# A change to a kernel

A Trainium2 kernel in Tile. Each change is traced through the code before it is run; then its result is given, and at the end why.

## The inputs

From the reference program:

~~~python
kernel_name = 'mk_seq_postln_d1_jaxref_r4_66ff6c'
~~~

The reference program's inputs, by name, type and shape:

~~~text
L0_attn_hidden_states: float32 [1, 2048, 512]
L0_attn_w_qa: float32 [384, 512]
L0_attn_q_a_ln_w: float32 [384]
L0_attn_w_qb: float32 [3072, 384]
L0_attn_w_kva: float32 [192, 512]
L0_attn_kv_a_ln_w: float32 [128]
L0_attn_w_kvb: float32 [4096, 128]
L0_attn_w_o: float32 [512, 2048]
L0_ffn_weight: float32 [512, 512]
L0_ffn_scale_weight: float32 [512]
L0_ffn_bias: float32 [512]
~~~

## The kernel

This version passes the check below.

~~~python
import math
from contextlib import ExitStack
import concourse.bass as bass
import concourse.tile as tile
from concourse import mybir
from concourse._compat import with_exitstack
from concourse.masks import make_identity
F16 = mybir.dt.float16
BF16 = mybir.dt.bfloat16
F32 = mybir.dt.float32
F32R = mybir.dt.float32r
AF = mybir.ActivationFunctionType
ALU = mybir.AluOpType
AX = mybir.AxisListType
PSUM = bass.MemoryType.PSUM
DRAM = bass.MemoryType.DRAM
P = 128
S = 2048
HID = 512
H = 16
LT = 3
KT = 4
NB = 4
QB = 512
NPAIR = H // 2
SM_SCALE = 192 ** -0.5
V_UP = 1024.0
P_UP = 16384.0
NEG = -1.0e30
def chunks(nk):
    if nk <= 512:
        return [[(0, max(nk, 256))]]
    if nk <= 1024:
        return [[(0, nk // 2), (nk // 2, nk // 2)]]
    if nk == 1152:
        return [[(0, 384), (384, 384)], [(768, 384)]]
    r = nk - 1024
    if r <= 512:
        return [[(0, 512), (512, 512)], [(1024, r)]]
    return [[(0, 512), (512, 512)], [(1024, r // 2), (1024 + r // 2, r // 2)]]
@with_exitstack
def mla_block(ctx: ExitStack, tc: tile.TileContext, a, out):
    nc = tc.nc
    dram = ctx.enter_context(tc.tile_pool(name="dram", bufs=1, space=DRAM))
    const = ctx.enter_context(tc.tile_pool(name="const", bufs=1))
    small = ctx.enter_context(tc.tile_pool(name="small", bufs=6))
    def move(queue, dst, src):
        queue.dma_start(dst.bitcast(F32), src.bitcast(F32))
    def split(ps, h, l, scale=None):
        if scale is None:
            nc.scalar.activation(h, ps, AF.Copy)
            nc.vector.tensor_tensor(l, ps, h.bitcast(F32), ALU.subtract)
        else:
            nc.scalar.activation(h, ps, AF.Copy, scale=scale)
            nc.vector.scalar_tensor_tensor(l, ps, scale, h.bitcast(F32), ALU.mult, ALU.subtract)
    cq_d = [dram.tile([P, 2, LT, QB], F32R, name=f"cq_d{b}") for b in range(NB)]
    wq_d = [dram.tile([P, 2, LT, 512], F32R, name=f"wq_d{g}") for g in range(4)]
    wpe_d = [dram.tile([P, 2, LT, 256], F32R, name=f"wpe_d{g}") for g in range(4)]
    wvo_d = [dram.tile([P, 2, 2, HID], F32R, name=f"wvo_d{p}") for p in range(NPAIR)]
    pe_d = [dram.tile([2, 2, P, QB], F32R, name=f"pe_d{g}") for g in range(2)]
    ot_d = [[dram.tile([P, 4, 256], F32, name=f"ot_d{b}_{p}") for p in range(NPAIR)] for b in range(NB)]
    ident = const.tile([P, P], F32, name="ident")
    make_identity(nc, ident)
    identb = const.tile([P, P], BF16, name="identb")
    nc.vector.tensor_copy(identb, ident)
    maskb = const.tile([P, P], BF16, name="maskb")
    nc.gpsimd.dma_start(maskb, a["mask"])
    ones = const.tile([P, 1], F32, name="ones")
    nhalf = const.tile([P, 4], F32, name="nhalf")
    nc.vector.memset(nhalf, -0.5)
    nc.scalar.activation(ones, nhalf[:, 0:1], AF.Copy, scale=-2.0)
    qln = const.tile([P, LT], F32, name="qln")
    nc.scalar.dma_start(qln, a["qln"])
    kvln = const.tile([P, 1], F32, name="kvln")
    nc.scalar.dma_start(kvln, a["kvln"])
    kvln_o = const.tile([P, 1], F32, name="kvln_o")
    nc.vector.tensor_scalar_mul(kvln_o, kvln, 1.0 / (V_UP * P_UP))
    rq = const.tile([P, S // P], F32, name="rq")
    ctx_kv = ctx.enter_context(ExitStack())
    kv = ctx_kv.enter_context(tc.tile_pool(name="kv", bufs=1))
    Kn = kv.tile([P, 2, S], F32R, name="Kn")
    Kp = kv.tile([P, 2, S], F32R, name="Kp")
    V = [kv.tile([P, 2, 4, P], F16, name=f"V{b}") for b in range(NB)]
    with tc.tile_pool(name="ps_w", bufs=1, space=PSUM) as ps_w:
        ramp = V[3][:, 0].rearrange("p t d -> p (t d)")
        nc.vector.memset(ramp, 0.0)
        idle = ps_w.tile([P, 512], F32, name="idle")
        for _ in range(10):
            nc.tensor.matmul(idle, ramp[:, :P], ramp, start=True, stop=True)
    blk = ctx.enter_context(tc.tile_pool(name="blk", bufs=2, side="right"))
    ctx_p = ctx.enter_context(ExitStack())
    prj = ctx_p.enter_context(tc.tile_pool(name="prj", bufs=1, side="right"))
    psum = {}
    ctx_a = ctx.enter_context(ExitStack())
    psum["m"] = ctx_a.enter_context(tc.tile_pool(name="ps_m0", bufs=4, space=PSUM, side="right"))
    psum["s"] = ctx_a.enter_context(tc.tile_pool(name="ps_s0", bufs=2, space=PSUM))
    blk0 = ctx_a.enter_context(tc.tile_pool(name="blk0", bufs=2))
    pa = ctx_a.enter_context(tc.tile_pool(name="pa", bufs=1))
    pa2 = ctx_a.enter_context(tc.tile_pool(name="pa2", bufs=2))
    def split_tile(raw, n, name, step):
        h = pa.tile([P, KT, n], F32R, name=f"{name}_h")
        l = pa.tile([P, KT, n], F32R, name=f"{name}_l")
        for i in range(0, KT, step):
            split(raw[:, i : i + step], h[:, i : i + step], l[:, i : i + step])
        return h, l
    def weights_q(g, direct=None):
        if direct is None:
            wk = pa.tile([P, 4, P], F32, tag="wk", name=f"wk{g}")
            nc.scalar.dma_start(wk, a["wk"][:, 4 * g : 4 * g + 4])
        else:
            wk = direct[2]
        for lt in range(LT):
            sc = qln[:, lt : lt + 1]
            if direct is None:
                raw = pa2.tile([P, 256], F32, tag="wraw", name=f"rpe{g}_{lt}", bufs=4)
                nc.scalar.dma_start(raw, a["wpe"][:, lt, g])
            else:
                raw = direct[4][:, lt]
            if direct is None:
                to = pa2.tile([P, 2, 256], F32R, tag="st", name=f"wpst{g}_{lt}")
            else:
                to = direct[1][:, :, lt]
            split(raw, to[:, 0], to[:, 1], sc)
            move(nc.sync, wpe_d[g][:, :, lt], to)
        for lt in range(LT):
            sc = qln[:, lt : lt + 1]
            if direct is None:
                raw = pa2.tile([P, 4, P], F32, tag="wraw", name=f"wqb{g}_{lt}", bufs=4)
                nc.scalar.dma_start(raw, a["wqb"][g, :, lt])
            else:
                raw = direct[3][:, lt]
            ps = psum["m"].tile([P, 512], F32, tag="m", name=f"ps_wq{g}_{lt}")
            for j in range(4):
                nc.tensor.matmul(ps[:, j * P : (j + 1) * P], raw[:, j, :], wk[:, j, :], start=True, stop=True)
            st = pa2.tile([P, 2, 512], F32R, tag="st", name=f"wst{g}_{lt}")
            if direct is None:
                split(ps, st[:, 0], st[:, 1], sc)
                move(nc.sync, wq_d[g][:, :, lt], st)
            else:
                to = direct[0][:, :, lt]
                split(ps[:, :256], to[:, 0], to[:, 1], sc)
                split(ps[:, 256:], st[:, 0, 256:], st[:, 1, 256:], sc)
                move(nc.sync, wq_d[g][:, :, lt, :256], to)
                move(nc.sync, wq_d[g][:, :, lt, 256:], st[:, :, 256:])
            yield
    def weights_o(pool):
        def load(h):
            wv = pool.tile([P, P], F32, tag="wv", name=f"wv{h}")
            state["queue"].dma_start(wv, a["wv"][:, h])
            wo = pool.tile([P, HID], F32, tag="wo", name=f"wo{h}")
            state["queue"].dma_start(wo, a["wo"][:, h])
            return wv, wo
        raw = load(0)
        for h in range(H):
            wv, wo = raw
            if h + 1 < H:
                raw = load(h + 1)
            ps = psum["m"].tile([P, 512], F32, tag="m", name=f"ps_wo{h}")
            nc.tensor.matmul(ps, wv, wo, start=True, stop=True)
            st = pool.tile([P, 2, HID], F32R, tag="st", name=f"wost{h}", bufs=1)
            split(ps, st[:, 0], st[:, 1], kvln_o)
            put_off(wvo_d[h // 2][:, :, h % 2].bitcast(F32), st.bitcast(F32))
            yield
    def rsqrt(dst, ms, n, eps):
        t = small.tile([P, 4], F32, tag="rs", name="rs_t")
        nc.gpsimd.tensor_scalar_add(t[:, :n], ms, eps)
        nc.gpsimd.tensor_tensor(dst, t[:, :n], nhalf[:, :n], ALU.pow)
    def project_x(hb, wkv, wqa, direct=None, raws=None):
        b, o = hb // 2, (hb % 2) * 256
        half = slice(o, o + 256)
        xh = pa2.tile([P, KT, 256], F32R, tag="xh", name=f"xh{hb}")
        xl = pa2.tile([P, KT, 256], F32R, tag="xl", name=f"xl{hb}")
        for kt in range(0, KT, 2):
            if raws is None:
                xr = pa2.tile([P, 2, 256], F32, tag="wraw", name=f"xr{hb}_{kt}", bufs=4)
                nc.scalar.dma_start(xr, a["xT"][hb, :, kt : kt + 2])
            else:
                xr = raws[:, kt : kt + 2]
            split(xr, xh[:, kt : kt + 2], xl[:, kt : kt + 2])
        csk = pa.tile([P, 2, 2, 64], F32, tag="csk", name=f"csk{hb}")
        nc.scalar.dma_start(csk, a["csk"][hb])
        yield
        flip = []
        for i in range(2):
            ps = psum["m"].tile([P, 512], F32, tag="m", name=f"ps_kv{hb}_{i}")
            cols = slice(i * P, (i + 1) * P)
            n = 0
            for kt in range(KT):
                for x_, w_ in ((xh, wkv[0]), (xh, wkv[1]), (xl, wkv[0])):
                    nc.tensor.matmul(ps[:, :256], x_[:, kt, cols], w_[:, kt, :], start=n == 0, stop=n == 11)
                    n += 1
            junk = pa2.tile([P, P], F32, tag="junk", name="junk")
            ms = small.tile([P, 1], F32, tag="ms", name="ms")
            nc.scalar.activation(junk, ps[:, :P], AF.Square, scale=P ** -0.5, accum_out=ms)
            rot = pa2.tile([P, 2, 64], F32, tag="rot", name="rot")
            nc.vector.tensor_tensor(
                rot, ps[:, P:256].rearrange("p (a d) -> p a d", a=2), csk[:, i], ALU.mult
            )
            rk = small.tile([P, 2], F32, tag="rk", name="rk")
            rsqrt(rk[:, 0:1], ms, 1, 1e-6)
            nk = pa2.tile([P, P], F32, tag="nk", name="nk")
            nc.vector.tensor_scalar(nk, ps[:, :P], rk[:, 0:1], None, ALU.mult)
            kp = pa2.tile([P, 2, 64], F32, tag="kp", name="kp")
            for d in range(2):
                nc.gpsimd.tensor_tensor(kp[:, d, :], rot[:, 0, :], rot[:, 1, :], ALU.add)
            t = 2 * (hb % 2) + i
            vh, vl = V[b][:, 0, t, :], V[b][:, 1, t, :]
            nc.scalar.activation(vh, nk, AF.Copy, scale=V_UP)
            nc.vector.scalar_tensor_tensor(vl, nk, V_UP, vh, ALU.mult, ALU.subtract)
            flip.append((nk, kp))
            if i:
                query_norms()
            yield
        acc = pa2.tile([P, 256], F32, tag="acc", name=f"acc{hb}")
        for lt in range(LT):
            ps = psum["m"].tile([P, 512], F32, tag="m", name=f"ps_cq{hb}_{lt}")
            n = 0
            for kt in range(KT):
                for w_, x_ in ((wqa[0], xh), (wqa[0], xl), (wqa[1], xh)):
                    nc.tensor.matmul(
                        ps[:, :256], w_[:, kt, lt * P : (lt + 1) * P], x_[:, kt, :], start=n == 0, stop=n == 11
                    )
                    n += 1
            if direct is None:
                st = pa2.tile([P, 2, 256], F32R, tag="st", name=f"cqst{hb}_{lt}")
                split(ps[:, :256], st[:, 0], st[:, 1])
                move(nc.sync, cq_d[b][:, :, lt, half], st)
            else:
                split(ps[:, :256], direct[:, 0, lt, half], direct[:, 1, lt, half])
            sq = pa2.tile([P, 256], F32, tag="sq", bufs=1, name=f"sq{hb}_{lt}") if lt else acc
            nc.scalar.activation(sq, ps[:, :256], AF.Square, scale=(LT * P) ** -0.5)
            if lt:
                nc.vector.tensor_tensor(acc, acc, sq, ALU.add)
            if lt == 1:
                pt = psum["m"].tile([P, 2, 2, P], F32, tag="m", name=f"ps_kt{hb}")
                for i, (nk, kp) in enumerate(flip):
                    nc.tensor.transpose(pt[:, 0, i, :], nk, ident)
                    nc.tensor.transpose(pt[:, 1, i, :], kp.rearrange("p a d -> p (a d)"), ident)
                cols = slice(hb * 256, (hb + 1) * 256)
                for k_, K in ((0, Kn), (1, Kp)):
                    split(pt[:, k_].rearrange("p a c -> p (a c)"), K[:, 0, cols], K[:, 1, cols])
            yield
        norms.append((hb, acc))
    norms = []
    def query_norms():
        while norms:
            hb, acc = norms.pop()
            ps = psum["m"].tile([P, 512], F32, tag="m", name=f"ps_rq{hb}")
            for t in range(2):
                nc.tensor.matmul(ps[:, t : t + 1], acc[:, t * P : (t + 1) * P], ones, start=True, stop=True)
            msq = small.tile([P, 2], F32, tag="msq", name="msq")
            nc.vector.tensor_copy(msq, ps[:, :2])
            rc = rq[:, 2 * hb : 2 * hb + 2]
            rsqrt(rc, msq, 2, 1e-6)
            nc.gpsimd.tensor_scalar_mul(rc, rc, SM_SCALE)
    state = {"queue": nc.gpsimd}
    later = []
    def put_off(dst, src, n=0):
        if state["queue"] is nc.gpsimd:
            nc.gpsimd.dma_start(dst, src)
        else:
            later.append([n, dst, src])
    def put_in(all=False):
        kept = []
        for n, dst, src in later:
            if n == 0 or all:
                nc.sync.dma_start(dst, src)
            else:
                kept.append([n - 1, dst, src])
        later[:] = kept
    def load_block(b):
        if b == NB:
            return
        cq = prj.tile([P, 2, LT, QB], F32R, tag="cq", name=f"cq{b}")
        if b:
            move(state["queue"], cq, cq_d[b])
        cs = prj.tile([P, 2, QB], F32, tag="cs", name=f"cs{b}")
        (state["queue"] if b else nc.sync).dma_start(cs, a["csq"][b])
        state["cq"], state["cs"] = cq, cs
    def load_wq(b, p):
        if b == NB:
            return
        w = state["wq", b, p] = prj.tile([P, 2, LT, 256], F32R, tag="wq", name=f"wq{b}_{p}")
        c0 = (p % 2) * 256
        move(state["queue"], w, wq_d[p // 2][:, :, :, c0 : c0 + 256])
    def load_wpe(b, g):
        if b == NB:
            return
        w = state["wpe", b, g] = prj.tile([P, 2, LT, 256], F32R, tag="wpe", name=f"wpe{b}_{g}")
        move(state["queue"], w, wpe_d[g])
    def project_pe(b, g, direct=None):
        if direct is None and ("wpe", b, g) not in state:
            load_wpe(b, g)
        w = state.pop(("wpe", b, g)) if direct is None else direct
        cq, cs = state["cq"], state["cs"]
        prod = prj.tile([P, 2, 2, QB], F32, tag="prod", name=f"prod{b}_{g}")
        for x in range(2):
            ps = psum["m"].tile([P, QB], F32, tag="m", name=f"ps_pe{b}_{g}_{x}")
            n = 0
            for lt in range(LT):
                for i, k in ((0, 0), (0, 1), (1, 0)):
                    nc.tensor.matmul(
                        ps, w[:, i, lt, x * P : (x + 1) * P], cq[:, k, lt, :], start=n == 0, stop=n == 8
                    )
                    n += 1
            for k in range(2):
                nc.vector.tensor_tensor(prod[:, k, x, :], ps, cs[:, k ^ x, :], ALU.mult)
            if x:
                if b or g == 3:
                    load_wpe(*((b, g + 1) if g < 3 else (b + 1, 0)))
            yield
        rp, tp = prod[:, 0], prod[:, 1]
        eng = nc.vector if (b, g) == (0, 0) else nc.gpsimd
        eng.tensor_tensor(rp[:, 0, :], rp[:, 0, :], rp[:, 1, :], ALU.subtract)
        eng.tensor_tensor(rp[:, 1, :], tp[:, 0, :], tp[:, 1, :], ALU.add)
        ph = prj.tile([P, 2, QB], F32R, tag="ph", name=f"ph{b}_{g}")
        pl = tp.bitcast(F32R)
        nc.scalar.activation(ph, rp, AF.Copy)
        if b:
            nc.vector.tensor_tensor(pl, rp, ph.bitcast(F32), ALU.subtract)
        pe = blk.tile([P, 4, QB], F32R, tag="pe", name=f"pe{b}_{g}")
        if b == 0 or (b, g) == (1, 0):
            for j in range(4):
                q = slice(32 * j, 32 * j + 32)
                for x in range(2):
                    nc.scalar.activation(pe[32 * x : 32 * x + 32, j, :], rp[q, x, :], AF.Copy)
                    (nc.gpsimd if (b, g) == (0, 0) and j % 2 else nc.vector).tensor_tensor(
                        pe[64 + 32 * x : 96 + 32 * x, j, :], rp[q, x, :], ph[q, x, :].bitcast(F32), ALU.subtract
                    )
        else:
            for i, src in enumerate((ph, pl)):
                put_off(pe_d[g % 2][i].rearrange("x p n -> p x n").bitcast(F32), src.bitcast(F32))
            for i in range(2):
                for x in range(2):
                    r0 = 64 * i + 32 * x
                    put_off(
                        pe[r0 : r0 + 32].bitcast(F32),
                        pe_d[g % 2][i, x].rearrange("(j r) n -> r j n", j=4).bitcast(F32),
                        1,
                    )
        state["pe", b, g] = pe
    def project_nope(b, p, direct=None):
        if direct is None and ("wq", b, p) not in state:
            load_wq(b, p)
        w = state.pop(("wq", b, p)) if direct is None else direct
        cq = state["cq"]
        qn = blk.tile([P, 2, 2, QB], F32R, tag="qn", name=f"qn{b}_{p}")
        for j in range(2):
            ps = psum["m"].tile([P, QB], F32, tag="m", name=f"ps_qn{b}_{p}_{j}")
            n = 0
            for lt in range(LT):
                for i, k in ((0, 0), (0, 1), (1, 0)):
                    nc.tensor.matmul(
                        ps, w[:, i, lt, j * P : (j + 1) * P], cq[:, k, lt, :], start=n == 0, stop=n == 8
                    )
                    n += 1
            split(ps, qn[:, 0, j, :], qn[:, 1, j, :], kvln)
            if j == 1:
                state["qn", b, p] = qn
                if b or p == NPAIR - 1:
                    load_wq(*((b, p + 1) if p + 1 < NPAIR else (b + 1, 0)))
                if p == NPAIR - 1:
                    load_block(b + 1)
            yield
    def project(b, p):
        if p % 2 == 0:
            yield from project_pe(b, p // 2)
        yield from project_nope(b, p)
    def score(ps, c0, w, b, p, j, qt, masked):
        qs = slice(qt * P, (qt + 1) * P)
        qn = state["qn", b, p]
        pe = state["pe", b, p // 2]
        qh, ql = qn[:, 0, j, qs], qn[:, 1, j, qs]
        qp = pe[:, 2 * (p % 2) + j, qs]
        by_product = b == 0 or b == 3 and j == 0
        ops = [(qh, Kn, 0), (qh, Kn, 1), (ql, Kn, 0), (qp, Kp, 0), (qp, Kp, 1)]
        n = 0
        for lhs, K, i in ops:
            nc.tensor.matmul(ps[:, :w], lhs, K[:, i, c0 : c0 + w], start=n == 0, stop=n == 4)
            if n == 1 and masked is not None and by_product:
                nc.tensor.matmul(ps[:, masked : masked + P], identb, maskb, start=False, stop=False)
            n += 1
        if masked is not None and not by_product:
            dg = ps[:, masked : masked + P]
            nc.vector.tensor_tensor(dg, dg, maskb, ALU.add)
    def head_scores(pool, b, p, j, qt, nk, prev):
        t = 4 * b + qt
        r = rq[:, t : t + 1]
        cks = chunks(nk)
        nt = len(cks)
        neg = small.tile([P, 2], F32, tag="neg", name="neg")
        tiles = []
        for ti, ck in enumerate(cks):
            if b == 2 and ti == 1:
                ps = psum["t"].tile([P, 1, 512], F32, tag="t", name=f"s{b}_{p}_{qt}_{j}_{ti}", bufs=2)
            else:
                ps = psum["s"].tile(
                    [P, 2, 512], F32, tag="s", name=f"s{b}_{p}_{qt}_{j}_{ti}", bufs=2 if b == 2 else 3
                )
            w = ck[0][1]
            for ci, (c0, w) in enumerate(ck):
                d = nk - P - c0
                score(ps[:, ci, :], c0, w, b, p, j, qt, d if 0 <= d < w else None)
            v = ps[:, : len(ck), :w]
            if ti == nt - 1 == 0:
                next(prev, None)
            nc.vector.tensor_reduce(neg[:, ti : ti + 1], v, axis=AX.XY, op=ALU.max, negate=True)
            tiles.append((v, ck[0][0], len(ck), w))
            if ti < nt - 1:
                next(prev, None)
                next(prev, None)
        bias = small.tile([P, 1], F32, tag="bias", name="bias")
        if nt == 1:
            nc.vector.tensor_scalar(bias, neg[:, 0:1], r, None, ALU.mult)
        else:
            nc.vector.tensor_scalar(bias, neg[:, 0:1], neg[:, 1:2], r, ALU.min, ALU.mult)
        for _ in prev:
            pass
        pr = pool.tile([P, nk], F32, tag="pr", name=f"pr{b}_{p}_{qt}_{j}")
        sums = small.tile([P, 2], F32, tag="sums", name="sums")
        for ti, (v, c0, n, w) in enumerate(tiles):
            nc.scalar.activation(
                pr[:, c0 : c0 + n * w].rearrange("p (a c) -> p a c", a=n),
                v,
                AF.Exp,
                bias=bias,
                scale=r,
                accum_out=sums[:, ti : ti + 1],
            )
        inv = small.tile([P, 1], F32, tag="inv", name="inv")
        if nt == 1:
            nc.vector.tensor_scalar(inv, sums[:, 0:1], 1.0 / P_UP, None, ALU.mult)
        else:
            nc.vector.tensor_scalar(inv, sums[:, 0:1], sums[:, 1:2], 1.0 / P_UP, ALU.add, ALU.mult)
        nc.vector.reciprocal(inv, inv)
        return pr, inv
    def head_probs(pool, b, p, j, qt, nk, PT, pr, inv):
        hl = pool.tile([P, 2, nk], F16, tag="hl", name=f"hl{b}_{p}_{qt}_{j}")
        step = nk if nk <= 1024 else nk // 2
        cuts = [slice(c, c + step) for c in range(0, nk, step)]
        for c in cuts:
            nc.scalar.activation(hl[:, 0, c], pr[:, c], AF.Copy, scale=inv)
        yield
        for c in cuts:
            nc.vector.scalar_tensor_tensor(hl[:, 1, c], pr[:, c], inv, hl[:, 0, c], ALU.mult, ALU.subtract)
            if c != cuts[-1]:
                yield
        n2 = 2 * nk
        nc.sync.dma_start_transpose(
            PT[:, j * n2 : (j + 1) * n2].rearrange("p (k q) -> p k q", q=P), hl.rearrange("p a c -> p (a c)")
        )
        put_in()
    def pair_scores(pool, b, p, qt, nk):
        t = 4 * b + qt
        r = rq[:, t : t + 1]
        w = max(nk, 256)
        ps = psum["s"].tile([P, 2, 512], F32, tag="s", name=f"s{b}_{p}_{qt}")
        for j in range(2):
            score(ps[:, j, :], 0, w, b, p, j, qt, nk - P)
        neg = small.tile([P, 2], F32, tag="neg", name="neg")
        nc.vector.tensor_reduce(neg, ps[:, :, :nk], axis=AX.X, op=ALU.max, negate=True)
        bias = small.tile([P, 2], F32, tag="bias", name="bias")
        nc.vector.tensor_scalar(bias, neg, r, None, ALU.mult)
        pr = pool.tile([P, 2, nk], F32, tag="pr", name=f"pr{b}_{p}_{qt}")
        sums = small.tile([P, 2], F32, tag="sums", name="sums")
        for j in range(2):
            nc.scalar.activation(
                pr[:, j, :], ps[:, j, :nk], AF.Exp, bias=bias[:, j : j + 1], scale=r, accum_out=sums[:, j : j + 1]
            )
        inv = small.tile([P, 2], F32, tag="inv", name="inv")
        nc.vector.tensor_scalar(inv, sums, 1.0 / P_UP, None, ALU.mult)
        nc.vector.reciprocal(inv, inv)
        return pr, inv
    def pair_probs(pool, b, p, qt, nk, PT, pr, inv):
        hl = pool.tile([P, 2, 2, nk], F16, tag="hl", name=f"hl{b}_{p}_{qt}")
        for j in range(2):
            iv = inv[:, j : j + 1]
            nc.scalar.activation(hl[:, j, 0, :], pr[:, j, :], AF.Copy, scale=iv)
            nc.vector.scalar_tensor_tensor(hl[:, j, 1, :], pr[:, j, :], iv, hl[:, j, 0, :], ALU.mult, ALU.subtract)
        nc.sync.dma_start_transpose(
            PT[:, : 4 * nk].rearrange("p (k q) -> p k q", q=P), hl.rearrange("p j a c -> p (j a c)")
        )
        yield
    def values(b, p, qt, nk, PT):
        kts = nk // P
        v = PT[:, : 4 * nk].rearrange("p (j a k q) -> p j a k q", j=2, a=2, k=kts)
        ps = psum["m"].tile([P, 512], F32, tag="m", name=f"o{b}_{p}_{qt}")
        n = 0
        for k in range(kts):
            if k == kts // 2:
                yield
            vt = V[k // 4]
            for i, l in ((0, 0), (0, 1), (1, 0)):
                nc.tensor.matmul(
                    ps[:, :256], vt[:, i, k % 4, :], v[:, :, l, k, :], start=n == 0, stop=n == 3 * kts - 1
                )
                n += 1
        ot = blk.tile([P, 256], F32, tag="ot", name=f"ot{b}_{p}_{qt}")
        nc.scalar.activation(ot, ps[:, :256], AF.Copy)
        put_off(ot_d[b][p][:, qt, :], ot)
        yield
    fillers = []
    def fill(n=1):
        while n > 0 and fillers:
            try:
                next(fillers[0])
                n -= 1
            except StopIteration:
                fillers.pop(0)
    def drain():
        while fillers:
            fill()
    wkv_r = blk.tile([P, KT, 256], F32, tag="pe", name="wkv_r")
    wqa_r = blk.tile([P, KT, LT * P], F32, tag="pe", name="wqa_r")
    x_r = [blk.tile([P, KT, 256], F32, tag="qn", name=f"x_r{hb}") for hb in range(2)]
    wqb_r = prj.tile([P, LT, 4, P], F32, tag="prod", name="wqb_r")
    wpe_r = prj.tile([P, LT, 256], F32, tag="ph", name="wpe_r")
    wk0 = pa.tile([P, 4, P], F32, tag="wk", name="wk0")
    for kt in range(0, KT, 2):
        nc.sync.dma_start(x_r[0][:, kt : kt + 2], a["xT"][0, :, kt : kt + 2])
        nc.sync.dma_start(wkv_r[:, kt : kt + 2], a["wkv"][:, kt : kt + 2])
    for kt in range(0, KT, 2):
        nc.sync.dma_start(wqa_r[:, kt : kt + 2], a["wqa"][:, kt : kt + 2])
    nc.sync.dma_start(x_r[1], a["xT"][1])
    nc.sync.dma_start(wk0, a["wk"][:, 0:4])
    nc.sync.dma_start(wqb_r, a["wqb"][0])
    nc.sync.dma_start(wpe_r, a["wpe"][:, :, 0])
    load_block(0)
    wpe0 = prj.tile([P, 2, LT, 256], F32R, tag="wpe", name="wpe0_0")
    wq0 = prj.tile([P, 2, LT, 256], F32R, tag="wq", name="wq0_0")
    wkv = split_tile(wkv_r, 256, "wkv", 2)
    wqa = split_tile(wqa_r, LT * P, "wqa", 1)
    for hb in range(2):
        for _ in project_x(hb, wkv, wqa, state["cq"], x_r[hb]):
            pass
    for _ in weights_q(0, (wq0, wpe0, wk0, wqb_r, wpe_r)):
        pass
    query_norms()
    for _ in project_nope(0, 0, wq0):
        pass
    for _ in project_pe(0, 0, wpe0):
        pass
    for _ in weights_q(1):
        pass
    def rest_of_x():
        for i in range(2, 8):
            yield from project_x(i, wkv, wqa)
        query_norms()
    def rest_of_w():
        for g in range(2, 4):
            yield from weights_q(g)
    side = [rest_of_x(), rest_of_w()]
    probs, vals = [], []
    def flush():
        while probs:
            for _ in probs.pop():
                pass
    def units(pool, ring, b):
        lag = min(ring.shape[1] // (2048 * (b + 1)) - 1, 3)
        for p in range(NPAIR):
            put_in(True)
            if p + 1 < NPAIR:
                fillers.append(project(b, p + 1))
            elif b + 1 < NB:
                fillers.append(project(b + 1, 0))
            if b == NB - 1 and p == NPAIR - 1:
                ctx_p.close()
                state["pcr"] = ctx.enter_context(tc.tile_pool(name="pcr", bufs=2, side="right", reuse_waits="tile"))
            for qt in range(4):
                nk = (4 * b + qt + 1) * P
                if (b, p, qt) == (0, NPAIR - 1, 3):
                    s0, PT = -4 * nk, prj.tile([P, 4 * nk], F16, tag="prod", name="carry")
                else:
                    s0 = room(2048 * (b + 1), ring.shape[1])
                    PT = ring[:, s0 : s0 + 4 * nk]
                vg = values(b, p, qt, nk, PT)
                if nk <= 512:
                    pi = pair_scores(pool, b, p, qt, nk)
                    flush()
                    probs.append(pair_probs(pool, b, p, qt, nk, PT, *pi))
                    fill()
                    next(side[0], None)
                    if p and qt % 2:
                        next(side[1], None)
                    if qt % 2:
                        next(side[0], None)
                    run_values(lag)
                    run_values(lag)
                else:
                    for j in range(2):
                        prev = probs.pop() if probs else iter(())
                        pi = head_scores(pool, b, p, j, qt, nk, prev)
                        probs.append(head_probs(pool, b, p, j, qt, nk, PT, *pi))
                        if b == 2 and j == 0 and qt % 2:
                            next(side[0])
                        early = b == 1 and p + 1 < NPAIR
                        if j != early or qt == 0 and (early or b == 2 and p > 0):
                            fill()
                        run_values(lag)
                vals.append([vg, 0, s0, s0 + 4 * nk])
            drain()
    def half_values():
        next(vals[0][0])
        vals[0][1] += 1
        if vals[0][1] == 2:
            vals.pop(0)
    def run_values(depth):
        for _ in range(1 + len(vals) - depth):
            half_values()
    def room(n, size):
        while True:
            for c in range(0, size - n + 1, n):
                if all(c + n <= v[2] or c >= v[3] for v in vals):
                    return c
            if len(vals) == 1:
                flush()
            half_values()
    def finish():
        flush()
        while vals:
            half_values()
    ring0 = pa.tile([P, 3 * 2048], F16, name="ring0")
    units(blk0, ring0, 0)
    for g in side:
        for _ in g:
            pass
    flush()
    while len(vals) > 1:
        half_values()
    ctx_a.close()
    ctx_m = ctx.enter_context(ExitStack())
    psum["m"] = ctx_m.enter_context(tc.tile_pool(name="ps_m", bufs=2, space=PSUM, side="right", reuse_waits="tile"))
    blk13 = ctx_m.enter_context(tc.tile_pool(name="blk13", bufs=2, reuse_waits="tile"))
    ring = blk13.tile([P, 12 * 2048], F16, name="ring", bufs=1)
    side[:] = [weights_o(blk13)]
    state["queue"] = nc.sync
    with tc.manual_schedule(engines={mybir.EngineType.PE, mybir.EngineType.SP}):
        for b in range(1, NB):
            with ExitStack() as ctx_s:
                for k in ("t", "s") if b == 2 else "s":
                    psum[k] = ctx_s.enter_context(
                        tc.tile_pool(name=f"ps_{k}{b}", bufs=1, space=PSUM, reuse_waits="tile")
                    )
                units(blk13, ring, b)
        put_in(True)
    state["queue"] = nc.gpsimd
    pcr = state["pcr"]
    wvo = [pcr.tile([P, 2, 2, HID], F32R, name=f"wvo{p}", bufs=1) for p in range(2)]
    for p in range(2):
        move(nc.gpsimd, wvo[p], wvo_d[p])
    ps_a = ctx.enter_context(tc.tile_pool(name="ps_a", bufs=4, space=PSUM, reuse_waits="tile"))
    finish()
    ctx_m.close()
    ctx_kv.close()
    ps_f = ctx.enter_context(tc.tile_pool(name="ps_f", bufs=2, space=PSUM, reuse_waits="tile"))
    pc = ctx.enter_context(tc.tile_pool(name="pc", bufs=1, reuse_waits="tile"))
    wvo += [pc.tile([P, 2, 2, HID], F32R, name=f"wvo{p}") for p in range(2, 6)]
    for p in range(2, 6):
        move(nc.gpsimd, wvo[p], wvo_d[p])
    fsc = pc.tile([P, HID], F32, name="fsc")
    nc.gpsimd.dma_start(fsc, a["fsc"].partition_broadcast(P))
    fb = pc.tile([P, HID], F32, name="fb")
    nc.gpsimd.dma_start(fb, a["fb"].partition_broadcast(P))
    fw = pc.tile([P, 2, KT, HID], F32R, name="fw")
    ohl = [[pc.tile([P, 4, 256], F32R, name=f"ohl{p}_{i}") for i in range(2)] for p in range(4)]
    wvo += [pc.tile([P, 2, 2, HID], F32R, name=f"wvo{p}") for p in range(6, NPAIR)]
    for p in range(6, NPAIR):
        move(nc.gpsimd, wvo[p], wvo_d[p])
    def load_fw(kt):
        raw = pc.tile([P, HID], F32, tag="xb", name=f"fraw{kt}", bufs=2)
        nc.scalar.dma_start(raw, a["fw"][:, kt])
        nc.vector.tensor_tensor(raw, raw, fsc, ALU.mult)
        split(raw, fw[:, 0, kt, :], fw[:, 1, kt, :])
    def layer_norm(dst, src):
        st = small.tile([P, 6], F32, tag="bn", name="bn")
        nc.vector.bn_stats(st, src)
        mv = small.tile([P, 2], F32, tag="mv", name="mv")
        nc.vector.bn_aggr(mv, st)
        r = small.tile([P, 1], F32, tag="lnr", name="lnr")
        rsqrt(r, mv[:, 1:2], 1, 1e-5)
        nc.vector.tensor_scalar(dst, src, mv[:, 0:1], r, ALU.subtract, ALU.mult)
    def latent(b, p, last):
        o = pcr.tile([P, 4, 256], F32, tag="o", name=f"o{b}_{p}")
        nc.sync.dma_start(o, ot_d[b][p])
        if last and p >= 4:
            oh, ol = ohl[p - 4]
        else:
            oh = pcr.tile([P, 4, 256], F32R, tag="oh", name=f"oh{b}_{p}")
            ol = pcr.tile([P, 4, 256], F32R, tag="ol", name=f"ol{b}_{p}")
        split(o, oh, ol)
        return oh, ol
    def accumulate(acc, p, t, oh, ol):
        for j in range(2):
            c = slice(j * P, (j + 1) * P)
            for n, (l, i) in enumerate(((oh, 0), (oh, 1), (ol, 0))):
                nc.tensor.matmul(
                    acc,
                    l[:, t, c],
                    wvo[p][:, i, j, :],
                    start=p == 0 and j == 0 and n == 0,
                    stop=p == NPAIR - 1 and j == 1 and n == 2,
                )
    def residual(b, t, acc):
        x = pc.tile([P, HID], F32, tag="x", name=f"x{b}_{t}", bufs=4)
        nc.sync.dma_start(x, a["x"][4 * b + t])
        nc.vector.tensor_tensor(x, acc, x, ALU.add)
        return x
    def first_norm(b, t, x):
        x1 = pc.tile([P, HID], F32, tag="x1", name=f"x1_{b}_{t}", bufs=4)
        layer_norm(x1, x)
        return x1
    def ffn(t, x1):
        pt = ps_f.tile([P, KT, P], F32, tag="tp", name=f"tp{t}")
        for kt in range(KT):
            nc.tensor.transpose(pt[:, kt, :], x1[:, kt * P : (kt + 1) * P], ident)
        xt = pc.tile([P, 2, KT, P], F32R, tag="xt", name=f"xt{t}", bufs=2)
        split(pt, xt[:, 0], xt[:, 1])
        xb = pc.tile([P, HID], F32, tag="xb", name=f"xb{t}", bufs=2)
        nc.gpsimd.tensor_tensor(xb, x1, fb, ALU.add)
        yield 1
        ps = ps_f.tile([P, HID], F32, tag="ff", name=f"ff{t}")
        n = 0
        for kt in range(KT):
            for l, i in ((0, 0), (0, 1), (1, 0)):
                nc.tensor.matmul(ps, xt[:, l, kt, :], fw[:, i, kt, :], start=n == 0, stop=n == 11)
                n += 1
        nc.vector.tensor_tensor(xb, ps, xb, ALU.add)
        layer_norm(xb, xb)
        nc.sync.dma_start(out[0, t * P : (t + 1) * P, :], xb)
    late = []
    def advance(n=1):
        for _ in range(n):
            if late and next(late[0], None) is None:
                late.pop(0)
    ET = mybir.EngineType
    CUT = 2
    with tc.manual_schedule(engines={ET.PE}):
        order = [(b, p) for b in range(NB) for p in range(NPAIR)]
        cuts = {order[0]: latent(0, 0, False)}
        for b in range(NB):
            last = b == NB - 1
            accs = [ps_a.tile([P, HID], F32, tag="acc", name=f"acc{b}_{t}") for t in range(4)]
            for p in range(CUT if last else NPAIR):
                nxt = order[NPAIR * b + p + 1]
                cuts[nxt] = latent(*nxt, nxt[0] == NB - 1)
                for t in range(4):
                    accumulate(accs[t], p, t, *cuts[b, p])
                    if (p, t) in ((1, 2), (2, 0), (2, 2), (3, 0), (3, 2), (4, 0), (4, 2), (5, 0)):
                        advance()
                if b == 0 and p >= 4:
                    load_fw(p - 4)
            if last:
                for p in range(CUT + 1, NPAIR):
                    cuts[b, p] = latent(b, p, True)
            if not last:
                xs = [residual(b, t, accs[t]) for t in range(4)]
                late += [ffn(4 * b + t, first_norm(b, t, xs[t])) for t in range(4)]
                continue
            for t in range(4):
                for i, p in enumerate(range(CUT, NPAIR)):
                    accumulate(accs[t], p, t, *cuts[b, p])
                    advance(((2, 0, 0, 1, 1, 0), (1, 1, 0, 1, 1, 0), (1, 0, 1, 0, 1, 0), (0, 0, 0, 0, 1, 0))[t][i])
                late.append(ffn(4 * b + t, first_norm(b, t, residual(b, t, accs[t]))))
        while late:
            advance()
def _layout(i):
    import numpy as np
    x = np.asarray(i["L0_attn_hidden_states"])[0]
    wqa = np.asarray(i["L0_attn_w_qa"])
    wqb = np.asarray(i["L0_attn_w_qb"]).reshape(H, 192, LT * P)
    wkva = np.asarray(i["L0_attn_w_kva"])
    wkvb = np.asarray(i["L0_attn_w_kvb"]).reshape(H, 256, P)
    wo = np.asarray(i["L0_attn_w_o"])
    d = {}
    d["x"] = x.reshape(S // P, P, HID)
    d["xT"] = x.T.reshape(KT, P, 2 * NB, 256).transpose(2, 1, 0, 3)
    pe = wkva[P:]
    w = np.concatenate([wkva[:P], pe, pe[32:], pe[:32]], 0)
    d["wkv"] = w.T.reshape(KT, P, 256).transpose(1, 0, 2)
    d["wqa"] = wqa.T.reshape(KT, P, LT * P).transpose(1, 0, 2)
    d["qln"] = np.asarray(i["L0_attn_q_a_ln_w"]).reshape(LT, P).T
    d["kvln"] = np.asarray(i["L0_attn_kv_a_ln_w"]).reshape(P, 1)
    d["wqb"] = wqb[:, :P].reshape(4, 4, P, LT, P).transpose(0, 2, 3, 1, 4)
    wpe = wqb[:, P:].reshape(4, 4, 2, 32, LT, P)
    d["wpe"] = wpe.transpose(5, 4, 0, 2, 1, 3).reshape(P, LT, 4, 256)
    d["wk"] = wkvb[:, :P].transpose(1, 0, 2)
    d["wv"] = wkvb[:, P:].transpose(1, 0, 2)
    d["wo"] = wo.T.reshape(H, P, HID).transpose(1, 0, 2)
    d["fw"] = np.asarray(i["L0_ffn_weight"]).T.reshape(KT, P, HID).transpose(1, 0, 2)
    d["fsc"] = np.asarray(i["L0_ffn_scale_weight"])
    d["fb"] = np.asarray(i["L0_ffn_bias"])
    f32 = np.float32
    power = (10000.0 ** (np.arange(0, 64, 2) / 64)).astype(f32)
    freqs = np.outer(np.arange(S, dtype=f32), f32(1) / power).astype(f32)
    cos = np.cos(freqs.astype(np.float64)).astype(f32)
    sin = np.sin(freqs.astype(np.float64)).astype(f32)
    csq = np.stack([np.tile(cos.T, (4, 1)), np.tile(sin.T, (4, 1))], 1)
    d["csq"] = csq.reshape(P, 2, NB, QB).transpose(2, 0, 1, 3)
    csk = np.stack([np.concatenate([cos, cos], 1), np.concatenate([-sin, sin], 1)], 1)
    d["csk"] = csk.reshape(2 * NB, 2, P, 2, 64).transpose(0, 2, 1, 3, 4)
    d["mask"] = np.triu(np.full((P, P), NEG, f32), 1)
    return {k: np.ascontiguousarray(v) for k, v in d.items()}
def kernel(**inputs):
    import concourse.bacc as bacc
    from concourse.bass_utils import run_bass_kernel_spmd
    arrays = _layout(inputs)
    nc = bacc.Bacc("TRN2", target_bir_lowering=False, num_devices=1)
    args = {
        k: nc.dram_tensor(f"in_{k}_dram", v.shape, mybir.dt.from_np(v.dtype), kind="ExternalInput").ap()
        for k, v in arrays.items()
    }
    out = nc.dram_tensor("out_0_dram", (1, S, HID), F32, kind="ExternalOutput").ap()
    with tile.TileContext(nc, schedule_with_timeline_sim=True) as tc:
        mla_block(tc, args, out)
    r = run_bass_kernel_spmd(nc, [{f"in_{k}_dram": v for k, v in arrays.items()}], core_ids=[0])
    return r.results[0]["out_0_dram"]
~~~

## The check

Each version is built for the chip and then run in the instruction-level simulator with its race detector on. The run must end, and the outputs must be finite and agree with the reference within bounds. A version can fail by a data race, a semaphore race, a deadlock, NaN or inf, wrong values, a read of memory that it has not written, or a refusal by the build. The simulator fills memory that was never written with NaN and refuses most reads of bytes that still belong to an earlier tile. Tile gives a tile its slot at its first write; tiles of one tag take their slots in the order in which the code first writes them, while other ready work may be reordered; a deadlock over slots is found when the kernel is built.

## Change 1, to the kernel above

~~~diff
--- before.py
+++ after.py
@@ -56,8 +56,6 @@
     cq_d = [dram.tile([P, 2, LT, QB], F32R, name=f"cq_d{b}") for b in range(NB)]
     wq_d = [dram.tile([P, 2, LT, 512], F32R, name=f"wq_d{g}") for g in range(4)]
     wpe_d = [dram.tile([P, 2, LT, 256], F32R, name=f"wpe_d{g}") for g in range(4)]
-    wvo_d = [dram.tile([P, 2, 2, HID], F32R, name=f"wvo_d{p}") for p in range(NPAIR)]
-    pe_d = [dram.tile([2, 2, P, QB], F32R, name=f"pe_d{g}") for g in range(2)]
     ot_d = [[dram.tile([P, 4, 256], F32, name=f"ot_d{b}_{p}") for p in range(NPAIR)] for b in range(NB)]
     ident = const.tile([P, P], F32, name="ident")
     make_identity(nc, ident)
@@ -143,23 +141,11 @@
                 move(nc.sync, wq_d[g][:, :, lt, :256], to)
                 move(nc.sync, wq_d[g][:, :, lt, 256:], st[:, :, 256:])
             yield
-    def weights_o(pool):
-        def load(h):
-            wv = pool.tile([P, P], F32, tag="wv", name=f"wv{h}")
-            state["queue"].dma_start(wv, a["wv"][:, h])
-            wo = pool.tile([P, HID], F32, tag="wo", name=f"wo{h}")
-            state["queue"].dma_start(wo, a["wo"][:, h])
-            return wv, wo
-        raw = load(0)
-        for h in range(H):
-            wv, wo = raw
-            if h + 1 < H:
-                raw = load(h + 1)
-            ps = psum["m"].tile([P, 512], F32, tag="m", name=f"ps_wo{h}")
-            nc.tensor.matmul(ps, wv, wo, start=True, stop=True)
-            st = pool.tile([P, 2, HID], F32R, tag="st", name=f"wost{h}", bufs=1)
-            split(ps, st[:, 0], st[:, 1], kvln_o)
-            put_off(wvo_d[h // 2][:, :, h % 2].bitcast(F32), st.bitcast(F32))
+    def value_output(p, wvo, wv, wo, pool, tag):
+        for j in range(2):
+            ps = pool.tile([P, HID], F32, tag=tag, name=f"ps_wo{2 * p + j}")
+            nc.tensor.matmul(ps, wv[j], wo[j], start=True, stop=True)
+            split(ps, wvo[:, 0, j, :], wvo[:, 1, j, :], kvln_o)
             yield
     def rsqrt(dst, ms, n, eps):
         t = small.tile([P, 4], F32, tag="rs", name="rs_t")
@@ -314,30 +300,20 @@
         eng.tensor_tensor(rp[:, 0, :], rp[:, 0, :], rp[:, 1, :], ALU.subtract)
         eng.tensor_tensor(rp[:, 1, :], tp[:, 0, :], tp[:, 1, :], ALU.add)
         ph = prj.tile([P, 2, QB], F32R, tag="ph", name=f"ph{b}_{g}")
-        pl = tp.bitcast(F32R)
         nc.scalar.activation(ph, rp, AF.Copy)
-        if b:
-            nc.vector.tensor_tensor(pl, rp, ph.bitcast(F32), ALU.subtract)
         pe = blk.tile([P, 4, QB], F32R, tag="pe", name=f"pe{b}_{g}")
-        if b == 0 or (b, g) == (1, 0):
-            for j in range(4):
-                q = slice(32 * j, 32 * j + 32)
-                for x in range(2):
-                    nc.scalar.activation(pe[32 * x : 32 * x + 32, j, :], rp[q, x, :], AF.Copy)
-                    (nc.gpsimd if (b, g) == (0, 0) and j % 2 else nc.vector).tensor_tensor(
-                        pe[64 + 32 * x : 96 + 32 * x, j, :], rp[q, x, :], ph[q, x, :].bitcast(F32), ALU.subtract
-                    )
-        else:
-            for i, src in enumerate((ph, pl)):
-                put_off(pe_d[g % 2][i].rearrange("x p n -> p x n").bitcast(F32), src.bitcast(F32))
-            for i in range(2):
-                for x in range(2):
-                    r0 = 64 * i + 32 * x
-                    put_off(
-                        pe[r0 : r0 + 32].bitcast(F32),
-                        pe_d[g % 2][i, x].rearrange("(j r) n -> r j n", j=4).bitcast(F32),
-                        1,
-                    )
+        quick = b == 0 or g == 0
+        for j in range(4):
+            q = slice(32 * j, 32 * j + 32)
+            for x in range(2):
+                to = pe[32 * x : 32 * x + 32, j, :]
+                if quick:
+                    nc.scalar.activation(to, rp[q, x, :], AF.Copy)
+                else:
+                    nc.gpsimd.tensor_copy(to, rp[q, x, :])
+                (nc.gpsimd if not quick or (b, g) == (0, 0) and j % 2 else nc.vector).tensor_tensor(
+                    pe[64 + 32 * x : 96 + 32 * x, j, :], rp[q, x, :], ph[q, x, :].bitcast(F32), ALU.subtract
+                )
         state["pe", b, g] = pe
     def project_nope(b, p, direct=None):
         if direct is None and ("wq", b, p) not in state:
@@ -559,13 +535,33 @@
         lag = min(ring.shape[1] // (2048 * (b + 1)) - 1, 3)
         for p in range(NPAIR):
             put_in(True)
+            if b and p % 2 == 0 and p + 2 < NPAIR:
+                fillers.append(project_pe(b, p // 2 + 1))
             if p + 1 < NPAIR:
-                fillers.append(project(b, p + 1))
+                fillers.append(project(b, p + 1) if b == 0 else project_nope(b, p + 1))
             elif b + 1 < NB:
                 fillers.append(project(b + 1, 0))
+            if b == NB - 1 and p == NPAIR - 2:
+                wv = state["wv"] = blk.tile([P, H, P], F32, tag="pe", name="wv")
+                nc.sync.dma_start(wv, a["wv"])
+                wo = state["wo"] = [pool.tile([P, 4, HID], F32, tag="wo", name="wo0", bufs=1)]
+                nc.sync.dma_start(wo[0], a["wo"][:, 0:4])
             if b == NB - 1 and p == NPAIR - 1:
                 ctx_p.close()
-                state["pcr"] = ctx.enter_context(tc.tile_pool(name="pcr", bufs=2, side="right", reuse_waits="tile"))
+                pcr = state["pcr"] = ctx.enter_context(
+                    tc.tile_pool(name="pcr", bufs=2, side="right", reuse_waits="tile")
+                )
+                wvo = state["wvo"] = [pcr.tile([P, 2, 2, HID], F32R, name=f"wvo{p}", bufs=1) for p in range(2)]
+                wv, wo = state["wv"], state["wo"]
+                for i in range(2):
+                    fillers.append(
+                        value_output(
+                            i, wvo[i], [wv[:, 2 * i + j] for j in range(2)], [wo[0][:, 2 * i + j] for j in range(2)],
+                            psum["m"], "m",
+                        )
+                    )
+                wo.append(blk.tile([P, 4, HID], F32, tag="qn", name="wo1"))
+                nc.sync.dma_start(wo[1], a["wo"][:, 4:8])
             for qt in range(4):
                 nk = (4 * b + qt + 1) * P
                 if (b, p, qt) == (0, NPAIR - 1, 3):
@@ -591,8 +587,6 @@
                         prev = probs.pop() if probs else iter(())
                         pi = head_scores(pool, b, p, j, qt, nk, prev)
                         probs.append(head_probs(pool, b, p, j, qt, nk, PT, *pi))
-                        if b == 2 and j == 0 and qt % 2:
-                            next(side[0])
                         early = b == 1 and p + 1 < NPAIR
                         if j != early or qt == 0 and (early or b == 2 and p > 0):
                             fill()
@@ -632,7 +626,7 @@
     psum["m"] = ctx_m.enter_context(tc.tile_pool(name="ps_m", bufs=2, space=PSUM, side="right", reuse_waits="tile"))
     blk13 = ctx_m.enter_context(tc.tile_pool(name="blk13", bufs=2, reuse_waits="tile"))
     ring = blk13.tile([P, 12 * 2048], F16, name="ring", bufs=1)
-    side[:] = [weights_o(blk13)]
+    side[:] = []
     state["queue"] = nc.sync
     with tc.manual_schedule(engines={mybir.EngineType.PE, mybir.EngineType.SP}):
         for b in range(1, NB):
@@ -644,28 +638,23 @@
                 units(blk13, ring, b)
         put_in(True)
     state["queue"] = nc.gpsimd
-    pcr = state["pcr"]
-    wvo = [pcr.tile([P, 2, 2, HID], F32R, name=f"wvo{p}", bufs=1) for p in range(2)]
-    for p in range(2):
-        move(nc.gpsimd, wvo[p], wvo_d[p])
+    pcr, wvo, wv, wo = (state[k] for k in ("pcr", "wvo", "wv", "wo"))
+    for i, tag in ((2, "pe"), (3, "qn")):
+        wo.append(blk.tile([P, 4, HID], F32, tag=tag, name=f"wo{i}"))
+        nc.sync.dma_start(wo[i], a["wo"][:, 4 * i : 4 * i + 4])
     ps_a = ctx.enter_context(tc.tile_pool(name="ps_a", bufs=4, space=PSUM, reuse_waits="tile"))
     finish()
     ctx_m.close()
     ctx_kv.close()
     ps_f = ctx.enter_context(tc.tile_pool(name="ps_f", bufs=2, space=PSUM, reuse_waits="tile"))
     pc = ctx.enter_context(tc.tile_pool(name="pc", bufs=1, reuse_waits="tile"))
-    wvo += [pc.tile([P, 2, 2, HID], F32R, name=f"wvo{p}") for p in range(2, 6)]
-    for p in range(2, 6):
-        move(nc.gpsimd, wvo[p], wvo_d[p])
+    wvo += [pc.tile([P, 2, 2, HID], F32R, name=f"wvo{p}") for p in range(2, NPAIR)]
     fsc = pc.tile([P, HID], F32, name="fsc")
     nc.gpsimd.dma_start(fsc, a["fsc"].partition_broadcast(P))
     fb = pc.tile([P, HID], F32, name="fb")
     nc.gpsimd.dma_start(fb, a["fb"].partition_broadcast(P))
     fw = pc.tile([P, 2, KT, HID], F32R, name="fw")
     ohl = [[pc.tile([P, 4, 256], F32R, name=f"ohl{p}_{i}") for i in range(2)] for p in range(4)]
-    wvo += [pc.tile([P, 2, 2, HID], F32R, name=f"wvo{p}") for p in range(6, NPAIR)]
-    for p in range(6, NPAIR):
-        move(nc.gpsimd, wvo[p], wvo_d[p])
     def load_fw(kt):
         raw = pc.tile([P, HID], F32, tag="xb", name=f"fraw{kt}", bufs=2)
         nc.scalar.dma_start(raw, a["fw"][:, kt])
@@ -745,6 +734,12 @@
                 cuts[nxt] = latent(*nxt, nxt[0] == NB - 1)
                 for t in range(4):
                     accumulate(accs[t], p, t, *cuts[b, p])
+                    if b == 0 and p + 2 < NPAIR and t == 1:
+                        heads = [2 * (p + 2) + j for j in range(2)]
+                        for _ in value_output(
+                            p + 2, wvo[p + 2], [wv[:, h] for h in heads], [wo[h // 4][:, h % 4] for h in heads], ps_f, "ff"
+                        ):
+                            pass
                     if (p, t) in ((1, 2), (2, 0), (2, 2), (3, 0), (3, 2), (4, 0), (4, 2), (5, 0)):
                         advance()
                 if b == 0 and p >= 4:
~~~

### Trace

1. The hunks, in order.
 - `wvo_d` and `pe_d` (DRAM tiles) go away.
 - `weights_o` becomes `value_output`, which writes `wvo` in SBUF directly. Tags "wv", "wo" and "st" leave `blk13`.
 - `project_pe` drops the `pl` write and the DRAM round trip. Blocks 1 to 3 with g > 0 build `pe` on GpSimd.
 - `units` queues `project_pe(b, p // 2 + 1)` at even p for b ≥ 1. It adds `wv` (tag "pe"), `wo0` (`blk13`, tag "wo") and `wo1` (tag "qn"), opens `pcr`, and queues two `value_output` fillers.
 - The `next(side[0])` of block 2 goes, and `side[:] = []`.
 - The tail loads `wo2` and `wo3`, allocates all `wvo` in `pc`, and calls `value_output` from the b = 0 loop with `ps_f` tag "ff".

2. Removed DRAM tiles. Does any reader remain? `wvo_d` was read only by the removed `move` lines, and `pe_d` only by the removed else branch. Nothing refers to either name now.

3. `value_output` operands. `wv[:, 2 * i + j]` is [128, 128] and `wo[0][:, 2 * i + j]` is [128, 512], both F32, into one bank of 512 fp32. `split` reads PSUM on ScalarE and VectorE with one PSUM tensor input each. GpSimd is not involved, so the Trainium skill's PSUM page, which bars GpSimd from PSUM, is not breached.

4. The GpSimd `pe` path. `nc.gpsimd.tensor_copy(to, rp[q, x, :])` is SBUF to SBUF, as `prod` and `pe` are both SBUF tiles. The low part subtracts `ph[q, x, :]`, written just above by `nc.scalar.activation(ph, rp, AF.Copy)`. Both inputs start at partition 32j. Shapes are [32, 512] throughout. `pl` had no other reader, so dropping it loses nothing.

5. `pe` slots: `blk` has `bufs=2`. While p = 2g runs, `pe(b, g)` is live, and the early `pe(b, g + 1)` takes the slot of `pe(b, g - 1)`, last read by scores at p = 2g - 1. For b = 1, p = 0, `pe(1, 1)` takes the slot of `pe(0, 3)`, last read at (0, 7). Those scores are already issued, so this tag holds.

6. `prod` slots. `prod` lives in `prj` with `bufs=1`, and one other tile shares that tag: `PT = ... prj.tile([P, 4 * nk], F16, tag="prod", name="carry")` at (0, 7, 3). Is `carry` read out before `prod1_1` is first written?
 The first-write order in the tag is `prod1_0` (fillers at b = 0, p = 7, qt = 0 and 1), then `carry` (the transpose of the unit at qt = 3, emitted by the later `flush()`), then `prod1_1`.
 `carry` is read only by `values(0, 7, 3)`. After block 0, `while len(vals) > 1: half_values()` leaves exactly that entry, with its PE instructions not yet issued.

7. Block 1, p = 0 by hand. `lag = min(24576 // 4096 - 1, 3) = 3`, and `run_values(3)` makes `1 + len(vals) - 3` half steps. `fillers = [project_pe(1, 1), project_nope(1, 1)]`, and `early` is True.
 - qt = 0: `room(4096, 24576)` tests `c >= v[3]`. For `carry`, v[2] = -2048 and v[3] = 0, so c = 0 returns at once and forces no values.
 - qt = 0, j = 0: `j != early` holds, so `fill()` issues the nine matmuls of `ps_pe1_1_0` and the two VectorE multiplies into `prod1_1`. `len(vals)` = 1 gives no half step.
 - qt = 0, j = 1: `qt == 0 and early` holds, so `fill()` issues `ps_pe1_1_1` and its multiplies. No half step. `vals` grows to 2.
 - qt = 1, j = 0: `fill()` finishes `project_pe(1, 1)` (the tail after its last yield), then starts `project_nope(1, 1)`: nine matmuls into `ps_qn1_1_0`. 1 + 2 - 3 = 0 half steps. `vals` grows to 3.
 - qt = 2, j = 0: `fill()` issues `ps_qn1_1_1`. Then 1 + 3 - 3 = 1, the first half of `values(0, 7, 3)`. Its second half follows at j = 1.
 So the only reads of `carry` come on PE after the matmuls of `project_pe(1, 1)` and of `project_nope(1, 1)`.

8. Can PE reach those reads? The block 1 loop stands under `tc.manual_schedule(engines={mybir.EngineType.PE, mybir.EngineType.SP})`, so PE keeps the written order. `psum["m"]` is `ps_m` with `bufs=2`.
 - `ps_pe1_1_0` and `ps_pe1_1_1` take both slots. Each is released only after its two `nc.vector.tensor_tensor(prod[:, k, x, :], ps, ...)`.
 - Those multiplies are the first writes of `prod1_1`, which needs the one "prod" slot, held by `carry`.
 - `carry` is released by the matmuls of `values(0, 7, 3)`.
 - Ahead of them on PE stands `ps_qn1_1_0`, the third tile of tag "m", which waits for a slot held by `ps_pe1_1_0`.
 The cycle closes: multiply waits for `carry`, `carry` for values on PE, PE for an "m" slot, the slot for the multiply. Even without `project_nope`, the output tile `o0_7_3` of `values` is itself of tag "m" and comes after the same two.

9. Could another line break the cycle? `flush()` only runs the queued `pair_probs` or `head_probs` to its end, the transpose included, and one such transpose writes `carry`. `half_values` is reached from `run_values`, `room` and `finish`; the first two are counted above, and `finish` comes after block 3. VectorE's freedom to reorder does not help, since both multiplies target the same unallocated tile. Before the change, at p = 0 only `project(1, 1)` was queued, with p odd and so no `project_pe`; `prod1_1` came at p = 1, after `carry` had been read at qt = 2 of p = 0. The moved line is what opens the cycle.

10. Remaining places. `wv` takes the slot of `pe(3, 2)`, last read at p = 5. `wo1` takes that of `qn(3, 6)`, and `wo2` and `wo3` those of `pe(3, 3)` and `qn(3, 7)`; all readers are issued earlier. Each is 8 KiB per partition, like the tile it replaces. `wo0` adds 8 KiB to `blk13` against 9 KiB removed. `wvo[p + 2]` is written at p and first read at p + 2. `ps_a` with 4 banks and `ps_f` with 2 × 2 make 8. These close.

11. Weighing: one fault stands, the slot cycle among `carry`, `prod1_1` and the two "m" banks. It follows from the written PE order and the buffer counts, so it holds on every schedule and should be found when the kernel is built. The forecast is a deadlock.

Verdict before the run: it deadlocks (chance of passing: 4 in 100).

### Result

The version deadlocked.

~~~text
DeadlockException: Deadlock detected!
Tile prod1_1_3411 (needed by I-3422, InstTensorTensor from kernel.py::293) is waiting for a slot of tag 'prod' of pool 'prj' (bufs=1); all of that tag's slots are held by carry_3298.
Tile ps_qn1_1_0_3512 (needed by I-3513, InstMatmult from kernel.py::329) is waiting for a slot of tag 'm' of pool 'ps_m' (bufs=2); all of that tag's slots are held by ps_pe1_1_0_3412, ps_pe1_1_1_3450.
If the tiles on a line above must be live at the same time, raise bufs= for their tag or give some of them another tag.
  line 808, in kernel: with tile.TileContext(nc, schedule_with_timeline_sim=True) as tc:
~~~

## Trying a fix

Step 8 found this cycle: I-3422 wants `prod1_1` while `carry` fills "prod" (bufs=1), and I-3513 wants `ps_qn1_1_0` while `ps_pe1_1_0` and `ps_pe1_1_1` hold "m" (bufs=2). `carry` needs a slot that gates no earlier PE instruction; "ph", also 4 KiB, costs no space.

~~~diff
--- before.py
+++ after.py
@@ -566,5 +566,5 @@
                 nk = (4 * b + qt + 1) * P
                 if (b, p, qt) == (0, NPAIR - 1, 3):
-                    s0, PT = -4 * nk, prj.tile([P, 4 * nk], F16, tag="prod", name="carry")
+                    s0, PT = -4 * nk, prj.tile([P, 4 * nk], F16, tag="ph", name="carry")
                 else:
                     s0 = room(2048 * (b + 1), ring.shape[1])
~~~

The multiplies into `prod1_1` then wait only for `prod1_0`, so both "m" banks come free. `ph1_1` waits for `carry`, but PE needs `pe1_1` only at p = 2, after the values at p = 0, qt = 2. Tag "ph" stays at 4 KiB. The remaining risk is hidden behind the deadlock: GpSimd now copies shifted partitions of `rp` that GpSimd itself has just written, which other Q7 cores may own. A pass is likelier. Chance of passing: 77 in 100.

The patched version passed the check.

The run confirms that moving `carry` to "ph" cures the fault and that no second fault shows in the check; the patched version was not run on a chip. All hunks of the change stay. `ph1_1` now waits directly for `values(0, 7, 3)`, so the tail of `project_pe(1, 1)` cannot finish before it. The forecast's worry over GpSimd reading what other Q7 cores wrote did not come true in the check.

## Why change 1 failed

A slot is freed only by its tile's last use, and under `manual_schedule` PE keeps the written order, so where that use is on PE nothing ahead of it there may depend on a tile that waits for the slot. The rule comes from the code and the message.

On a chip. The build stops while the instructions are being ordered, so no program exists and nothing reaches a chip.

The trace in hindsight. The forecast of the trace was right. Step 8 decided it, on the counts of step 7. Three steps say something false. Step 1 says that the tail "allocates all `wvo` in `pc`", but `wvo0` and `wvo1` are tiles of `pcr`, made in `units`. Step 6 says "one other tile shares that tag", but `wqb_r` has the tag "prod" too; `weights_q(0, ...)` reads it before `prod0_0` is written, so the order that step 6 gives stands. The third is step 9, "`half_values` is reached from `run_values`, `room` and `finish`". There is a fourth caller, the `while len(vals) > 1` loop after block 0, which step 6 had already used; it stops at one entry, so the conclusion stands. The result answers the question of step 6: `carry` is still held when `prod1_1` is wanted. The slot and space counts of step 10 are supported by the patched version passing.

To carry over. When a generator is queued earlier under a manual engine order, find, for each tile it writes, the tile whose slot that one will take, and check that nothing ahead of the old tile's last use on a manually ordered engine waits for the new writes, directly or through other slots such as PSUM banks. The last use itself may be issued after the new writes, as the patch shows: `ph1_1` is written in the code before `values(0, 7, 3)` reads `carry`.
